# A change to a kernel

A Trainium2 kernel in raw Bass. Each change is traced through the code before it is run; then its result is given, and at the end why.

## The inputs

The reference program's inputs, by name, type and shape:

~~~text
x: float32 [12500, 256]
src: int32 [200000]
dst: int32 [200000]
edge_attr_3: float32 [200000, 3]
L0_gnn_W: float32 [256, 256]
L0_gnn_a_src: float32 [8, 32]
L0_gnn_a_dst: float32 [8, 32]
L0_gnn_edge_W: float32 [256, 3]
L0_gnn_edge_b: float32 [256]
L0_gnn_bias: float32 [256]
L0_mix_Wqkv: float32 [768, 256]
L0_mix_ln1_g: float32 [256]
L0_mix_ln1_b: float32 [256]
L0_mix_W1: float32 [256, 256]
L0_mix_b1: float32 [256]
L0_mix_W2: float32 [256, 256]
L0_mix_b2: float32 [256]
L0_mix_ln2_g: float32 [256]
L0_mix_ln2_b: float32 [256]
L0_ffn_Wr: float32 [256, 8]
L0_ffn_br: float32 [8]
L0_ffn_W1: float32 [8, 256, 512]
L0_ffn_b1: float32 [8, 512]
L0_ffn_W2: float32 [8, 512, 256]
L0_ffn_b2: float32 [8, 256]
L0_ffn_gamma: float32 [256]
L0_ffn_beta: float32 [256]
~~~

## The kernel

This version passes the check below. Parts that the changes do not touch are left out, as marked.

~~~python
import concourse.bass as bass
from concourse import mybir
from contextlib import ExitStack
F32 = mybir.dt.float32
# ... lines 5 to 10 stand in the diff
AX = mybir.AxisListType
P = 128
N = 12500
C = 256
H = 8
D = C // H
KC = C // P
NW = -(-N // P)
NP = NW * P
E = 200000
EF = 4
CH = 16
TC = -(-E // (P * CH))
T = TC * CH
EP = T * P
CE = TC * P
GT = 4
GP = 16
CX = C + H
RB = 3
R = 4
LAG = 2
BIG = 1.0e30
XP = 8
FF = 512
# ... lines 36 to 38 left out
UE = 4
BL = 7
NB = NW // BL
STEPS = -(-(T // GT + NW - 1) // UE) * UE
def run(eng, count, unroll, body, tail=0, times=1):
    wide = unroll * times
    for s in range(wide):
        body(s, s % unroll, s // unroll)
    turns = (count - wide - tail) // wide
    with eng.Fori(0, turns) as it:
        for k in range(wide):
            body(it * wide + (wide + k), k % unroll, it * times + (times + k // unroll))
    for s in range((turns + 1) * wide, count):
        body(s, s % unroll, s // unroll)
def since(s, n):
    return not isinstance(s, int) or s >= n
class Link:
    def __init__(self, eng, sem, s=0, each=0):
        self.eng, self.sem, self.base, self.each, self.n = eng, sem, s * each, each, 0
    def __call__(self, ins):
        ins.then_inc(self.sem, 1)
        self.n += 1
        assert not self.each or self.n <= self.each, (self.n, self.each)
        self.eng.wait_ge(self.sem, self.base + self.n)
class Phase:
# ... lines 64 to 70 left out
    def sb(self, name, shape, dt=F32):
        return self.ctx.enter_context(self.nc.sbuf_tensor(f"{self.name}_{name}", shape, dt))
    def ps(self, name, shape, dt=F32):
        return self.ctx.enter_context(self.nc.psum_tensor(f"{self.name}_{name}", shape, dt))
    def sem(self, name):
        s = self.ctx.enter_context(self.nc.semaphore(f"{self.name}_{name}"))
        self.nums.append(s)
        return s
    def block(self):
        self.ctx.callback(self.clear)
        return self.ctx.enter_context(self.nc.Block())
# ... lines 82 to 84 left out
    def sems(self, name, n):
        return [self.sem(f"{name}{k}") for k in range(n)]
def rows(dram, i, n=P):
    return dram[bass.ds(i * n, n), :]
def fold_attention_weights(nc, t, r):
    with Phase(nc, "fold") as f:
# ... lines 91 to 94 left out
        loaded, diag_ready, wa_ready, done = (f.sem(s) for s in ("loaded", "diag", "wa", "done"))
        block = f.block()
        @block.sync
        def _(sp):
            sp.dma_start(r.ident[:, :], t["c_ident"]).then_inc(loaded, 16)
            sp.dma_start(r.jrow[:, :], t["c_jrow"]).then_inc(loaded, 16)
            sp.dma_start(r.jcol[:, :], t["c_jcol"]).then_inc(loaded, 16)
# ... lines 102 to 108 left out
        def _(dve):
            dve.wait_ge(loaded, 8 * 16)
            for k in range(KC):
                for side in range(2):
                    nc.vector.tensor_scalar(a_diag[:, k, side, :], r.headsel[:, k * H:(k + 1) * H],
                                            a_col[:, k, side:side + 1], None, ALU.mult).then_inc(diag_ready, 1)
            dve.wait_ge(wa_ready, 1)
            nc.vector.tensor_copy(r.wall[:, :, 0:H], wa[:, :, 0:H]).then_inc(done, 1)
            nc.vector.tensor_copy(r.wall[:, :, CX:CX + H], wa[:, :, H:2 * H]).then_inc(done, 1)
        @block.tensor
        def _(pe):
            pe.wait_ge(diag_ready, 4)
            for k in range(KC):
                for j in range(KC):
                    last = nc.tensor.matmul(wa[:, k, :], w_nat[:, j, k * P:(k + 1) * P], a_diag[:, j, :, :],
                                            start=(j == 0), stop=(j == KC - 1))
            last.then_inc(wa_ready, 1)
def make_steps(nc, t, r, ph, tiles=GT, count=STEPS):
# ... lines 127 to 129 left out
    with Phase(nc, "steps") as f:
# ... lines 131 to 142 left out
        acc = f.ps("acc", [P, 2, 512])
        loaded, link_s, begun_s, acc_s, starts_s, laid = (
            f.sem(s) for s in ("loaded", "link", "begun", "acc", "starts", "laid"))
        block = f.block()
        @block.sync
        def _(sp):
            sp.dma_start(raw[:, :], t["last"]).then_inc(loaded, 16)
            sp.dma_start(sidx[:, :], t["c_sidx"]).then_inc(loaded, 16)
            sp.dma_start(gcol[:, :], t["c_gcol"]).then_inc(loaded, 16)
            sp.wait_ge(loaded, 48)
            sp.wait_ge(starts_s, 1)
            sp.dma_start(t["d_start"].rearrange("(w c) -> w c", c=chunks), start_int[:, :]).then_inc(laid, 16)
            sp.wait_ge(laid, 16)
            sp.dma_start(ph.start[:, :], t["d_start"][None, :]).then_inc(laid, 16)
            sp.wait_ge(laid, 32)
        @block.vector
        def _(dve):
            link = Link(dve, link_s)
# ... lines 161 to 166 left out
                nc.vector.tensor_scalar(begun[:, c, :], sidx[0:NW, :], start[:, c:c + 1], None,
                                        ALU.is_ge).then_inc(begun_s, 1)
            dve.wait_ge(acc_s, 1)
            for a in range(2):
                link(nc.vector.tensor_scalar(gs[:, a * half:(a + 1) * half], acc[:, a, 0:half],
                                             float(groups - 1), None, ALU.min))
            link(nc.vector.tensor_tensor(ws[:, :], sidx[:, :], gs[:, :], ALU.subtract))
            link(nc.vector.tensor_scalar(wc[:, :], ws[:, :], float(NW - 1), None, ALU.min))
            link(nc.vector.tensor_copy(ph.g_int[:, :], gs[:, :]))
            link(nc.vector.tensor_copy(ph.w_int[:, :], wc[:, :]))
# ... lines 177 to 183 stand in the diff
            for a in range(2):
                for c in range(chunks):
                    last = nc.tensor.matmul(acc[:, a, 0:half], ones[:, :], begun[:, c, a * half:(a + 1) * half],
                                            start=(c == 0), stop=(c == chunks - 1))
            last.then_inc(acc_s, 1)
def rstd_of(nc, link, var, v, a, y):
    link(nc.vector.tensor_scalar(v, var, LN_EPS, None, ALU.add))
    link(nc.vector.tensor_scalar(y.bitcast(I32), v.bitcast(I32), -0.5, float(0x5F3759DF), ALU.mult, ALU.add))
    for _ in range(3):
        link(nc.vector.tensor_tensor(a, y, y, ALU.mult))
        link(nc.vector.scalar_tensor_tensor(a, a, -0.5, v, ALU.mult, ALU.mult))
        link(nc.vector.scalar_tensor_tensor(y, a, 1.5, y, ALU.add, ALU.mult))
class Stats:
# ... lines 197 to 204 left out
    def close(self, dve, link, hold, u, last):
        link(last)
        dve.sem_inc(hold, 1)
# ... lines 208 to 211 left out
    def hand_over(self, dve, link, hold, u, last, var_s):
        link(last)
        dve.sem_inc(hold, 1)
# ... lines 215 to 227 left out
def node_pass(nc, t, r):
    with Phase(nc, "node") as f:
# ... lines 230 to 237 left out
        ex = f.sb("ex", [P, 2, 2, C])
# ... lines 239 to 241 left out
        off = f.sb("off", [P, 2, C])
# ... lines 243 to 249 left out
        x_in = f.sems("x_in", 2)
        stored = f.sems("stored", 2)
        (w_in, xn_s, xT_s, xTc_s, mm_s, h_s, h_hi_s, h_lo_s, neg_s, exp_s, k_s, v_s, kv_used, link_s, zero_s,
         sum_s) = (f.sem(s) for s in (
             "w_in", "xn", "xT", "xTc", "mm", "h", "h_hi", "h_lo", "neg", "exp", "k", "v", "kv_used",
             "link", "zero", "sum"))
        off_in, off_s, xb_s, var_s, rstd_s, pool_link = (
            f.sem(s) for s in ("off_in", "off", "xb", "var", "rstd", "pool_link"))
        block = f.block()
        @block.sync
        def _(sp):
            sp.dma_start(off[:, 0, :], t["be2"].broadcast_to([P, C])).then_inc(off_in, 16)
            sp.dma_start(off[:, 1, :], t["bias"].broadcast_to([P, C])).then_inc(off_in, 16)
# ... lines 263 to 283 left out
        def _(dve):
            nc.vector.memset(zero[:, :], 0.0).then_inc(zero_s, 1)
            def normal(m, u, b, blocks=None):
                if blocks is not None:
                    dve.wait_ge(rstd_s, blocks)
                nc.vector.tensor_scalar(xn[:, u, b, :], x[:, u, b, :], stats.mean(u, b), stats.scale(u, b),
                                        ALU.subtract, ALU.mult).then_inc(xn_s, 1)
# ... lines 291 to 295 left out
            def leave(m, w, u, b):
# ... lines 297 to 303 left out
                dve.wait_ge(exp_s, m + 1)
# ... lines 305 to 307 left out
                nc.vector.tensor_tensor(hsp[:, u, b, 1, :], h[:, u, b, 0:C + H], hsp[:, u, b, 0, :].bitcast(F32),
                                        ALU.subtract).then_inc(h_lo_s, 1)
# ... lines 310 to 329 left out
            for c in range(KC):
                nc.vector.tensor_tensor(r.kvbd[:, c, 0:P], p_sum[:, c, 0:P], r.headmask[:, :], ALU.mult).then_inc(link_s, 1)
                nc.vector.tensor_scalar(r.kvbd[:, c, P:P + 4], r.headsel[:, 0:4], p_sum[:, c, P:P + 1], None,
                                        ALU.mult).then_inc(link_s, 1)
        @block.gpsimd
        def _(pool):
            pool.wait_ge(off_in, 32)
            nc.gpsimd.tensor_tensor(off[:, 0, :], off[:, 0, :], off[:, 1, :], ALU.add).then_inc(off_s, 1)
# ... lines 338 to 340 left out
            def body(i, u, turn):
                pool.wait_ge(var_s, i + 1)
                stats.pool_close(Link(pool, pool_link, i, 1), u, r.power, rstd_s)
                pool.wait_ge(x_in[u], turn * 16 + 16)
                if since(i, 2):
                    pool.wait_ge(stored[u], turn * 80)
                pool.sem_inc(r.pool_hold, 1)
                for b in range(BL):
                    nc.gpsimd.tensor_tensor(xb[:, u, b, :], x[:, u, b, :], off[:, 0, :], ALU.add).then_inc(xb_s, 1)
            run(pool, NB, 2, body)
        @block.scalar
        def _(act):
            def turned(m, w):
                act.wait_ge(xT_s, m + 1)
                nc.scalar.copy(xnT[:, w, :], p_t[:, w, :]).then_inc(xTc_s, 1)
# ... lines 356 to 427 left out
def mixer(nc, t, r):
# ... lines 429 to 433 left out
    with Phase(nc, "mix") as f:
        w1 = f.sb("w1", [P, KC, C])
        w2 = f.sb("w2", [P, KC, C])
# ... lines 437 to 439 left out
        one = f.sb("one", [1, P])
# ... lines 441 to 463 left out
        block = f.block()
# ... lines 465 to 482 left out
            def body(i, u, turn):
                if not isinstance(i, int) or i + 2 < NB:
                    sp.wait_ge(yx_s, i * BL + BL)
                    load(i + 2, u)
                if since(i, 2):
                    sp.wait_ge(o_s, i * BL - BL)
                    sp.dma_start(block_rows(t["d_x1"], i - 2), o[:, u, :, :]).then_inc(stored[u], 16)
                sp.dma_start(x[:, u, :, :], block_rows(t["d_xb"], i)).then_inc(x_in[u], 16)
# ... lines 491 to 580 left out
        def _(pool):
# ... lines 582 to 598 left out
            def body(i, u, turn):
                for b in range(BL):
# ... lines 601 to 607 left out
                    if since(i, 1):
                        if b == 1:
                            close(stats2, var2_s, rstd2_s, 2 * i, i - 1, 1 - u)
                            pool.wait_ge(x_in[1 - u], (turn + u) * 16)
                            pool.sem_inc(r.pool_hold, 1)
# ... lines 613 to 628 left out
        def _(act):
            act.wait_ge(ready, 3 + KC)
            def turned(n, w):
                act.wait_ge(xT_s, n + 1)
                nc.scalar.copy(x1T[:, w, :], p_x[:, w, 0:C]).then_inc(xTc_s, 1)
# ... lines 634 to 657 left out
        def _(pe):
# ... lines 659 to 680 left out
            def inner(n, w):
# ... lines 682 to 713 left out
def edge_scores(nc, t, r, ph, al):
    W = GT * P
    with Phase(nc, "score") as f:
        hw = f.sb("hw", [P, UE, 2, CX], F32R)
        dstb = f.sb("dstb", [P, UE, W], I16)
        ea = f.sb("ea", [3 * EF, UE, W], F32R)
        mt = f.sb("mt", [P, UE, W], F32R)
# ... lines 721 to 730 left out
        ins = f.sems("ins", UE)
        gat, kept = f.sems("gat", RB), f.sems("kept", RB)
        w_in, src_in, mt_s, enc_s, hd_s, rel_s, pr_s, ad_s, red_s, add_s, ring_s, as_s, link_s = (f.sem(s) for s in (
            "w_in", "src_in", "mt", "enc", "hd", "rel", "pr", "ad", "red", "add", "ring", "as", "link"))
        block = f.block()
        PAIRS = GT // 2
        @block.sync
        def _(sp):
            sp.dma_start(src[:, :], t["src_col"]).then_inc(src_in, 16)
            sp.dma_start(ew[:, :].bitcast(F32), t["d_ew"]).then_inc(w_in, 16)
            def body(s, u, turn):
                if since(s, UE):
                    sp.wait_ge(hd_s, (s - UE) * PAIRS + PAIRS)
                g = sp.value_load(ph.g_int[0:1, bass.ds(s, 1)], min_val=0, max_val=T // GT - 1)
                w = sp.value_load(ph.w_int[0:1, bass.ds(s, 1)], min_val=0, max_val=NW - 1)
                sp.dma_start(hw[:, u, :, :].bitcast(F32), rows(t["d_hw"], w).rearrange("p (a c) -> p a c", a=2)).then_inc(ins[u], 16)
                sp.dma_start(dstb[:, u, :], t["dst_row"][:, bass.ds(g * W, W)].broadcast_to([P, W])).then_inc(ins[u], 16)
                sp.dma_start(ea[:, u, :].bitcast(F32), t["d_ea"][:, bass.ds(g * W, W)]).then_inc(ins[u], 16)
            run(sp, STEPS, UE, body, times=3)
            for u in range(UE):
                sp.wait_ge(ins[u], 48 * (STEPS // UE))
        @block.gpsimd
        def _(pool):
            last_batch = T // GP - 1
            def indices(i, u):
                nc.gpsimd.tensor_copy(sring[:, u, :], src[:, bass.ds(i * GP, GP)]).then_inc(ring_s, 1)
            def take(i, k, turn):
                pool.wait_ge(gat[k], turn * (16 * GP) + 16 * GP)
                pool.sem_inc(r.pool_hold, 1)
                nc.gpsimd.dma_start(t["d_g"][:, bass.ds(i * (GP * CX), GP * CX)],
                                    hg[:, k, :, :].rearrange("p k c -> p (k c)")).then_inc(kept[k], 16)
                nc.gpsimd.tensor_copy(al[:, bass.ds(i * (GP * H), GP * H)].rearrange("p (k h) -> p k h", h=H),
                                      hg[:, k, :, C:CX]).then_inc(as_s, GP // GT)
            def body(i, u, turn):
                k = u % RB
                pool.wait_ge(ring_s, i + 1)
                pool.sem_inc(r.pool_hold, 1)
                if since(i, RB):
                    pool.wait_ge(kept[k], (turn * 2 + u // RB) * 16)
                    pool.sem_inc(r.pool_hold, 1)
                    pool.wait_ge(as_s, i * (GP // GT) - (RB - 1) * (GP // GT))
                    pool.sem_inc(r.pool_hold, 1)
                for j in range(GP):
                    if j == GP // 2:
# ... lines 775 to 777 left out
                        if not isinstance(i, int) or i < last_batch:
                            indices(i + 1, (u + 1) % 2)
                    nc.gpsimd.indirect_dma_start(hg[:, k, j, :], None, t["d_h"][:, :],
                                                 bass.IndirectOffsetOnAxis(sring[:, u % 2, j:j + 1], 0)).then_inc(gat[k], 16)
            pool.wait_ge(src_in, 16)
            indices(0, 0)
            run(pool, T // GP, 2 * RB, body, tail=(T // GP) % (2 * RB))
            take(last_batch, last_batch % RB, last_batch // RB)
            for k in range(RB):
                pool.wait_ge(kept[k], 16 * -(-(T // GP - k) // RB))
        @block.vector
        def _(dve):
# ... lines 790 to 797 stand in the diff
                dve.wait_ge(ad_s, s * PAIRS + PAIRS)
                nc.vector.tensor_tensor(red[:, v, :], red[:, v, :], ad[:, v, :], ALU.add).then_inc(link_s, 1)
            def add(s, u):
                g = dve.value_load(ph.g_int[0:1, bass.ds(s, 1)], min_val=0, max_val=T // GT - 1)
                dve.wait_ge(link_s, s + 1)
                if since(s, 1):
                    dve.wait_ge(add_s, s)
                dve.sem_inc(r.hold, 1)
                dve.wait_ge(as_s, g + 1)
                dve.sem_inc(r.hold, 1)
                sl = al[:, bass.ds(g * (GT * H), GT * H)]
                nc.vector.tensor_tensor(sl, sl, red[:, u % 2, :], ALU.add).then_inc(add_s, 1)
            def multiply(s, p):
                m = s * PAIRS + p
# ... lines 812 to 815 left out
                nc.vector.tensor_tensor(pr[:, p, :].rearrange("p (k c) -> p k c", k=2),
                                        rel[:, p, :].rearrange("p (k c) -> p k c", k=2), p_hd[:, p, :, H:CX],
                                        ALU.mult).then_inc(pr_s, 1)
            def body(s, u, turn):
                v = u % 2
                if not isinstance(s, int) or s < STEPS - 1:
                    onehot(s + 1, (u + 1) % UE, turn + (u == UE - 1))
                for p in range(PAIRS):
# ... lines 824 to 826 left out
                for p in range(PAIRS):
                    m = s * PAIRS + p
                    dve.wait_ge(pr_s, m + 1)
                    nc.vector.tensor_reduce(red[:, v, p * 2 * H:(p + 1) * 2 * H],
                                            pr[:, p, :].rearrange("p (h d) -> p h d", d=D), AX.X, ALU.add).then_inc(red_s, 1)
# ... lines 832 to 836 left out
        def _(act):
            def destination(s, v, p):
                m = s * PAIRS + p
                act.wait_ge(pr_s, m + 1)
                if since(s, 2):
                    act.wait_ge(link_s, s - 1)
                nc.scalar.copy(ad[:, v, p * 2 * H:(p + 1) * 2 * H].rearrange("p (k h) -> p k h", k=2),
                               p_hd[:, p, :, 0:H]).then_inc(ad_s, 1)
            def body(s, u, turn):
                for p in range(PAIRS):
                    m = s * PAIRS + p
                    if since(s, 1):
                        destination(s - 1, (u - 1) % 2, p)
                    act.wait_ge(enc_s, m + 1)
                    if since(s, 1):
                        act.wait_ge(pr_s, m - 1)
                    nc.scalar.activation(rel[:, p, :], p_enc[:, p, :], ACT.Relu).then_inc(rel_s, 1)
            run(act, STEPS, UE, body, times=3)
            for p in range(PAIRS):
                destination(STEPS - 1, (STEPS - 1) % 2, p)
        @block.tensor
        def _(pe):
            pe.wait_ge(w_in, 16)
            def body(s, u, turn):
                v = u % 2
                pe.wait_ge(ins[u], turn * 48 + 48)
                pe.wait_ge(mt_s, s + 1)
                for p in range(PAIRS):
                    m = s * PAIRS + p
                    if since(s, 1):
                        pe.wait_ge(rel_s, m - 1)
                    for k in range(2):
                        e = slice((2 * p + k) * P, (2 * p + k + 1) * P)
                        last = nc.tensor.matmul(p_enc[:, p, k * C:(k + 1) * C], ea[:, u, e], ew[:, :],
                                                start=True, stop=True)
                    last.then_inc(enc_s, 1)
                    if since(s, 1):
                        pe.wait_ge(ad_s, m - 1)
                    for k in range(2):
                        e = slice((2 * p + k) * P, (2 * p + k + 1) * P)
                        for part in range(2):
                            last = nc.tensor.matmul(p_hd[:, p, k, 0:CX], mt[:, u, e], hw[:, u, part, :],
# ... lines 879 to 1018 stand in the diff
        hg = f.sb("hg", [P, R, GT, CX])
        x = f.sb("x", [P, 2, GT, CX])
        mm = f.sb("mm", [P, 2, GT, P])
        p_o = f.ps("p_o", [P, UE, 512])
        gat = f.sems("gat", R)
        dst_in, landed, x_s, den_s, m_s, o_s, acc_s = (
            f.sem(s) for s in ("dst_in", "landed", "x", "den", "m", "o", "acc"))
        block = f.block()
        G = T // GT
        @block.sync
        def _(sp):
            sp.dma_start(dst[:, :], t["dst_col"]).then_inc(dst_in, 16)
            def land(g, k, turn):
                sp.wait_ge(gat[k], turn * 16 + 16)
                sp.sem_inc(landed, 1)
            def body(g, k, turn):
                if since(g, LAG):
                    land(g - LAG, (k - LAG) % R, turn - 1 if k < LAG else turn)
                if since(g, R):
                    begin = sp.value_load(ph.start[0:1, bass.ds(g - R + 1, 1)], min_val=1, max_val=STEPS)
                    sp.wait_ge(x_s, begin)
                sp.dma_start(hg[:, k, :, :].rearrange("p k c -> p (k c)"),
                             t["d_g"][:, bass.ds(g * (GT * CX), GT * CX)]).then_inc(gat[k], 16)
            run(sp, G, R, body)
            for g in range(G - LAG, G):
                land(g, g % R, g // R)
            sp.wait_ge(dst_in, 16)
        @block.vector
        def _(dve):
            nc.vector.memset(acc[:, :, :], 0.0).then_inc(acc_s, 1)
            dve.wait_ge(dst_in, 16)
            def add(s, u):
                w = dve.value_load(ph.w_int[0:1, bass.ds(s, 1)], min_val=0, max_val=NW - 1)
# ... lines 1052 to 1055 left out
            def body(s, u, turn):
# ... lines 1057 to 1060 left out
                nc.vector.scalar_tensor_tensor(mm[:, v, :, :], r.jrow[:, None, :].broadcast_to([P, GT, P]),
                                               ph.w_node[:, bass.ds(s, 1)],
                                               dst[:, bass.ds(g * GT, GT), None].broadcast_to([P, GT, P]),
                                               ALU.add, ALU.is_equal).then_inc(m_s, 1)
                dve.wait_ge(landed, g + 1)
                dve.sem_inc(r.hold, 1)
                eg = ex[:, bass.ds(g * (GT * H), GT * H)].rearrange("p (k h) -> p k h", h=H)
                rows_g = hg[:, bass.ds(g & (R - 1), 1), :, 0:C].rearrange("p a k (h d) -> p (a k) h d", d=D)
                nc.vector.tensor_tensor(x[:, v, :, 0:C].rearrange("p k (h d) -> p k h d", h=H), rows_g,
                                        eg[:, :, :, None].broadcast_to([P, GT, H, D]), ALU.mult).then_inc(x_s, 1)
# ... lines 1071 to 1076 left out
        def _(act):
            def body(s, u, turn):
                g = act.value_load(ph.g_int[0:1, bass.ds(s, 1)], min_val=0, max_val=G - 1)
                if since(s, 2):
                    act.wait_ge(o_s, s - 1)
                nc.scalar.copy(x[:, u % 2, :, C:CX],
                               ex[:, bass.ds(g * (GT * H), GT * H)].rearrange("p (k h) -> p k h", h=H)).then_inc(den_s, 1)
            run(act, STEPS, UE, body, times=3)
# ... lines 1085 to 1098 left out
def node_update(nc, t, r, acc, spare):
    with Phase(nc, "upd") as f:
# ... lines 1101 to 1109 left out
        x1_in, stored = f.sems("x1_in", 2), f.sems("stored", 2)
        mul_s, x2_s, xf_s, xT_s, xTc_s, link_s, st_link, zero_s, mean_s, var_s, rstd_s, pool_link = (
            f.sem(s) for s in ("mul", "x2", "xf", "xT", "xTc", "link", "st_link", "zero", "mean", "var",
                               "rstd", "pool_link"))
        block = f.block()
        @block.sync
        def _(sp):
            def load(i, u):
                sp.dma_start(x1[:, u, :, :], block_rows(t["d_x1"], i)).then_inc(x1_in[u], 16)
            def store(i, u):
                sp.wait_ge(xTc_s, i * BL + BL)
                sp.sem_inc(r.hold, 1)
                sp.dma_start(t["d_xfT"][:, :, bass.ds(i * (BL * P), BL * P)], xfT[:, u, :, :]).then_inc(stored[u], 16)
            def body(i, u, turn):
                if not isinstance(i, int) or i + 2 < NB:
                    sp.wait_ge(x2_s, i * BL + BL)
                    load(i + 2, u)
                if since(i, 1):
                    store(i - 1, 1 - u)
# ... lines 1129 to 1136 left out
        def _(dve):
            nc.vector.memset(zero[:, :], 0.0).then_inc(zero_s, 1)
            tile = lambda n: acc[:, bass.ds(n, 1), 0:C].rearrange("p a c -> p (a c)")
            def divide(i, u):
# ... lines 1141 to 1144 left out
                for b in range(BL):
                    ab = acc[:, bass.ds(i * BL + b, 1), 0:C].rearrange("p a (h d) -> p (a h) d", h=H)
                    nc.vector.tensor_tensor(ab, ab, den[:, u, b, :, None].broadcast_to([P, H, D]),
                                            ALU.mult).then_inc(mul_s, 1)
            def look(i, u):
                for b in range(BL):
                    dve.wait_ge(x2_s, i * BL + b + 1)
                    dve.sem_inc(r.hold, 1)
                    last = stats.take(u, b, tile(i * BL + b))
                stats.hand_over(dve, Link(dve, st_link, i, 1), r.hold, u, last, var_s)
            def normal(i, u):
# ... lines 1156 to 1158 left out
                dve.sem_inc(r.hold, 1)
                nc.vector.tensor_copy(r.mu[:, bass.ds(i * BL, BL)], stats.mv[:, u, :, 0])
                nc.vector.tensor_copy(r.rs[:, bass.ds(i * BL, BL)], stats.rstd[:, u, :])
                for b in range(BL):
                    nc.vector.tensor_scalar(xf[:, u, b, :], tile(i * BL + b), stats.mean(u, b), stats.scale(u, b),
                                            ALU.subtract, ALU.mult).then_inc(xf_s, 1)
            def body(i, u, turn):
                if not isinstance(i, int) or i + 1 < NB:
                    divide(i + 1, 1 - u)
                look(i, u)
                if since(i, 1):
                    normal(i - 1, 1 - u)
# ... lines 1171 to 1174 left out
            nc.vector.tensor_scalar(r.mean[:, :], p_m[:, :], 1.0 / N, None, ALU.mult).then_inc(zero_s, 1)
        @block.gpsimd
        def _(pool):
            def body(i, u, turn):
                pool.wait_ge(x1_in[u], turn * 16 + 16)
                pool.sem_inc(r.pool_hold, 1)
                for b in range(BL):
                    pool.wait_ge(mul_s, i * BL + b + 1)
                    x2 = acc[:, bass.ds(i * BL + b, 1), 0:C].rearrange("p a c -> p (a c)")
                    nc.gpsimd.tensor_tensor(x2, x2, x1[:, u, b, :], ALU.add).then_inc(x2_s, 1)
                pool.wait_ge(var_s, i + 1)
                stats.pool_close(Link(pool, pool_link, i, 1), u, r.power, rstd_s)
            run(pool, NB, 2, body)
        @block.scalar
        def _(act):
            def body(i, u, turn):
                for b in range(BL):
                    act.wait_ge(xT_s, i * BL + b + 1)
                    if b == 0 and since(i, 2):
                        act.wait_ge(stored[u], turn * 16)
                    nc.scalar.copy(xfT[:, u, :, b * P:(b + 1) * P],
                                   p_x[:, (u * BL + b) % 2, 0:C].rearrange("p (k n) -> p k n", k=KC)).then_inc(xTc_s, 1)
            run(act, NB, 2, body)
# ... lines 1198 to 1217 left out
def route(nc, t, r, q):
    with Phase(nc, "route") as f:
        wr = f.sb("wr", [P, KC, XP])
        row = lambda n, w=XP: f.sb(n, [1, w])
        br, io, lg, ex, rw, big, sc, eq, pick, r2 = (row(n) for n in ("br", "io", "lg", "ex", "rw", "big", "sc", "eq", "pick", "r2"))
        s1, idx, top, tw = row("s1", 2), row("idx", 2), row("top", 2), row("tw", 2)
        idx_i = f.sb("idx_i", [1, 2], I32)
        one = f.sb("one", [1, P])
# ... lines 1226 to 1229 left out
        w_in, e_in, l_s, x_s, a_s, i_s, tw_s, pw_s, link_s = (
            f.sem(s) for s in ("w_in", "e_in", "l", "x", "a", "i", "tw", "pw", "link"))
        block = f.block()
# ... lines 1233 to 1248 left out
        def _(dve):
# ... lines 1250 to 1252 left out
            def exp():
# ... lines 1254 to 1286 left out
            dve.sem_inc(i_s, 1)
            link(V.tensor_copy(lg[:, 0:2], top[:, :]))
            softmax(tw[:, :], 2)
            dve.sem_inc(tw_s, 1)
# ... lines 1291 to 1299 left out
        def _(act):
            for n in range(3):
                act.wait_ge(x_s, n + 1)
                nc.scalar.activation(ex[:, :], lg[:, :], ACT.Exp).then_inc(a_s, 1)
        @block.tensor
        def _(pe):
            pe.wait_ge(w_in, 48)
            for c in range(KC):
                last = nc.tensor.matmul(p_l[:, :], r.mean[:, c:c + 1], wr[:, c, :], start=(c == 0), stop=(c == KC - 1))
            last.then_inc(l_s, 1)
            pe.wait_ge(tw_s, 1)
            nc.tensor.matmul(p_w[:, :], one[:, :], tw[:, :], start=True, stop=True).then_inc(pw_s, 1)
def experts(nc, t, r, q, acc, spare):
# ... lines 1313 to 1316 left out
    with Phase(nc, "ffn") as f:
# ... lines 1318 to 1324 left out
        xT_in = f.sems("xT_in", 2)
        stored = f.sems("stored", 2)
        f_s, h_s, y_s, sum_s, norm_s, o_s, xf_s, xfb_s, st_link, norm_link = (f.sem(s) for s in (
            "f", "h", "y", "sum", "norm", "o", "xf", "xfb", "st_link", "norm_link"))
        block = f.block()
# ... lines 1330 to 1338 left out
            def body(i, u, turn):
                if since(i, 2):
                    sp.wait_ge(f_s, i * J - J)
                load(i, u)
                if since(i, 2):
                    store(i - 2, u)
# ... lines 1345 to 1385 left out
            def body(i, u, turn):
                for b in range(B):
                    add_b2(i * B + b, u, b)
                if since(i, 1):
                    finish(i - 1, 1 - u)
# ... lines 1391 to 1393 left out
        def _(act):
            def body(i, u, turn):
                if since(i, 2):
                    act.wait_ge(y_s, i - 1)
                for j in range(J):
                    act.wait_ge(f_s, i * J + j + 1)
                    nc.scalar.activation(hT[:, u, j, :], p_f[:, j % 4, 0:B * P], ACT.Gelu,
                                         bias=q.b1[:, j // FK, j % FK:j % FK + 1]).then_inc(h_s, 1)
            run(act, NF, 2, body)
        @block.vector
        def _(dve):
            def normal_x2(i, u):
                if since(i, 2):
                    dve.wait_ge(xfb_s, i * B)
                for b in range(B):
                    n = i * B + b
                    nc.vector.tensor_scalar(xf[:, u, b, :], x2_of(n), r.mu[:, bass.ds(n, 1)], r.rs[:, bass.ds(n, 1)],
                                            ALU.subtract, ALU.mult).then_inc(xf_s, 1)
            def finish(i, u, turn):
# ... lines 1413 to 1420 left out
                dve.sem_inc(r.hold, 1)
                for b in range(B):
                    last = stats.take(u, b, o[:, u, b, :])
                stats.close(dve, Link(dve, st_link, i, 13), r.hold, u, last)
                for b in range(B):
                    last = nc.vector.scalar_tensor_tensor(o[:, u, b, :], o[:, u, b, :], stats.mean(u, b), q.g[:, :],
                                                          ALU.subtract, ALU.mult)
                Link(dve, norm_link, i, 1)(last)
                for b in range(B):
                    nc.vector.scalar_tensor_tensor(o[:, u, b, :], o[:, u, b, :], stats.scale(u, b), q.be[:, :],
                                                   ALU.mult, ALU.add).then_inc(norm_s, 1)
            def body(i, u, turn):
                normal_x2(i, u)
                if since(i, 1):
                    finish(i - 1, 1 - u, turn - 1 if u == 0 else turn)
            run(dve, NF, 2, body)
# ... lines 1437 to 1439 left out
def gps_layer(nc, t):
    with Phase(nc, "all") as f:
        r = Tensors()
        r.ident, r.jrow, r.jcol = f.sb("ident", [P, P]), f.sb("jrow", [P, P]), f.sb("jcol", [P, 1])
        r.headsel, r.valid = f.sb("headsel", [P, KC * H]), f.sb("valid", [P, NW])
        r.hold, r.pool_hold = f.sem("hold"), f.sem("pool_hold")
        r.power = f.sb("power", [P, 2, BL])
        r.kvbd, r.mean = f.sb("kvbd", [P, KC, P + 4]), f.sb("mean", [P, KC])
        with Phase(nc, "lin") as g:
            r.wall = g.sb("wall", [P, KC, C + 2 * H])
            r.headmask = g.sb("headmask", [P, P])
            split_edge_features(nc, t)
            fold_attention_weights(nc, t, r)
# ... lines 1453 to 1478 stand in the diff
    with Phase(nc, "split") as f:
        x = f.sb("x", [P, L])
        hi = f.sb("hi", [P, L], F32R)
        lo = f.sb("lo", [P, L], F32R)
        w = f.sb("w", [EF, C])
        whi = f.sb("whi", [EF, C], F32R)
        wlo = f.sb("wlo", [EF, C], F32R)
        x_in, hi_s, lo_s, out_s = (f.sem(s) for s in ("x_in", "hi", "lo", "out"))
        block = f.block()
# ... lines 1488 to 1502 left out
        def _(act):
            act.wait_ge(x_in, 32)
            nc.scalar.copy(whi[:, :], w[:, :]).then_inc(hi_s, 1)
            nc.scalar.copy(hi[:, :], x[:, :]).then_inc(hi_s, 1)
        @block.vector
        def _(dve):
            dve.wait_ge(hi_s, 2)
            nc.vector.tensor_tensor(wlo[:, :], w[:, :], whi[:, :].bitcast(F32), ALU.subtract).then_inc(lo_s, 1)
            nc.vector.tensor_tensor(lo[:, :], x[:, :], hi[:, :].bitcast(F32), ALU.subtract).then_inc(lo_s, 1)
def kernel(**inputs):
# ... lines 1513 to 1517 left out
    turn = lambda v: np.ascontiguousarray(v.T)
    src = np.pad(a["src"], (0, EP - E))
    dst = np.pad(a["dst"], (0, EP - E), constant_values=NP - 1)
    head = np.arange(C) // D
# ... lines 1522 to 1571 left out
~~~

## The check

Each version is built for the chip and then run in the instruction-level simulator with its race detector on. The run must end, and the outputs must be finite and agree with the reference within bounds. A version can fail by a data race, a semaphore race, a deadlock, NaN or inf, wrong values, a read of memory that it has not written, or a refusal by the build. The simulator fills memory that was never written with NaN and refuses most reads of bytes that still belong to an earlier tile. The race detector takes semaphore waits and drains, with what follows from them, as order. Queue order serves between TensorE's matmuls and transposes, except in the row-tile case below; on another engine it does not order a compute instruction's write after an earlier compute instruction's read, whatever the distance. It also counts as data races, when nothing orders them, two engines on one PSUM bank and 32-partition quadrant, reads included; two matmuls from different row tiles of one tiling mode into one bank and quadrant; and two Pool instructions in which different Q7 cores both read or both write the same 16 partitions, the cores being counted from each operand's start partition. A wait on an engine's compute instruction covers its earlier compute instructions. Most reads of SBUF or PSUM bytes last written under another tensor's name are refused, padding included.

## Change 1, to the kernel above

~~~diff
--- before.py
+++ after.py
@@ -5,6 +5,7 @@
 I32 = mybir.dt.int32
 I16 = mybir.dt.int16
 U32 = mybir.dt.uint32
+BF16 = mybir.dt.bfloat16
 F32R = mybir.dt.float32r
 ALU = mybir.AluOpType
 ACT = mybir.ActivationFunctionType
@@ -177,7 +178,6 @@
             link(nc.vector.tensor_scalar(ph.w_node[:, :], ws[:, :], float(P), None, ALU.mult))
             link(nc.vector.tensor_copy(start_int[:, :], start[:, :]))
             dve.sem_inc(starts_s, 1)
-            link(nc.vector.tensor_scalar(ph.j_node[:, :], ph.w_node[:, :], r.jcol[:, 0:1], None, ALU.add))
         @block.tensor
         def _(pe):
             pe.wait_ge(begun_s, chunks)
@@ -790,8 +790,8 @@
             nc.vector.memset(al[:, CE:CE + 4], 0.0)
             def onehot(s, u, turn):
                 dve.wait_ge(ins[u], turn * 48 + 48)
-                nc.vector.tensor_scalar(mt[:, u, :], dstb[:, u, :], ph.j_node[:, bass.ds(s, 1)], None,
-                                        ALU.is_equal).then_inc(mt_s, 1)
+                nc.vector.tensor_scalar(mt[:, u, :], dstb[:, u, :], ph.w_node[:, bass.ds(s, 1)], r.jcol[:, 0:1],
+                                        ALU.subtract, ALU.is_equal).then_inc(mt_s, 1)
             def finish(s, u):
                 v = u % 2
                 dve.wait_ge(red_s, s * PAIRS + PAIRS)
@@ -879,140 +879,150 @@
                                                     start=(part == 0), stop=(part == 1))
                     last.then_inc(hd_s, 1)
             run(pe, STEPS, UE, body, times=3)
-def edge_softmax(nc, t, r, al):
+def edge_softmax(nc, t, r, al, ex):
+    cols = lambda b: slice(b * 2, b * 2 + 2) if isinstance(b, int) else bass.ds(b * 2, 2)
     by_pair = lambda x, b: x[:, 0:T * H].rearrange("p (c b h) -> p c b h", c=CH, h=H)[:, :, bass.ds(b * 2, 2), :] \
         .rearrange("p c b h -> p b c h")
-    PIECE = CE // 8
+    PAIRS = TC // 2
+    NPC = 7
+    PIECE = CE // NPC
+    PB = PAIRS // NPC
     with Phase(nc, "soft") as f:
         a = f.sb("a", [P, CE])
-        db = f.sb("db", [P, CE + 4])
-        pen, ex = al, al
-        slot = f.sb("slot", [P, 2, 2, P])
-        back = f.sb("back", [P, 2, 2 * P])
-        trash = f.sb("trash", [P, 2, PIECE])
-        ends = f.sb("ends", [P, 2])
-        inner = f.sb("inner", [P, 1])
+        pen = f.sb("pen", [P, CE + 4], BF16)
+        tail = f.sb("tail", [P, CE], BF16)
+        slot = tail[:, 0:8 * P].bitcast(F32).rearrange("p (u b n) -> p u b n", u=2, b=2)
+        best = al
+        ends = f.sb("ends", [P, 4])
+        firstf = f.sb("firstf", [P, 2])
+        whole = f.sb("whole", [P, 1])
         srow = f.sb("srow", [1, 2, P])
-        crow = f.sb("crow", [1, P + H])
-        carry = f.sb("carry", [P, 1])
+        crow = r.kvbd[0:1, :, 0:P]
+        carry = f.sb("carry", [P, 2])
         one = f.sb("one", [1, 1])
         p_a = f.ps("p_a", [P, 2, 512])
         p_e = f.ps("p_e", [P, 2, 512])
-        p_row = f.ps("p_row", [1, 2, P])
-        p_c = f.ps("p_c", [P, 1])
-        link_s, slot_s, turned, got = (f.sem(s) for s in ("t_link", "t_slot", "t_turned", "t_got"))
-        with nc.Block() as block:
-            @block.vector
-            def _(dve):
-                def body(b, u, turn):
-                    link = Link(dve, link_s, b, 1)
-                    o = slot[:, u, :, :].rearrange("p b (c h) -> p b c h", h=H)
-                    if since(b, 2):
-                        dve.wait_ge(turned, b - 1)
-                    link(nc.vector.tensor_copy(o, by_pair(al, b)))
-                    nc.vector.scalar_tensor_tensor(slot[:, u, :, :], slot[:, u, :, :], 0.2, slot[:, u, :, :],
-                                                   ALU.mult, ALU.max).then_inc(slot_s, 1)
-                run(dve, TC // 2, 2, body)
-            @block.tensor
-            def _(pe):
-                def body(b, u, turn):
-                    pe.wait_ge(slot_s, b + 1)
-                    if since(b, 2):
-                        pe.wait_ge(got, b - 1)
-                    for k in range(2):
-                        last = nc.tensor.transpose(p_a[:, u, k * P:(k + 1) * P], slot[:, u, k, :], r.ident[:, :])
-                    last.then_inc(turned, 1)
-                run(pe, TC // 2, 2, body)
-            @block.scalar
-            def _(act):
-                def body(b, u, turn):
-                    act.wait_ge(turned, b + 1)
-                    nc.scalar.copy(a[:, bass.ds(b * (2 * P), 2 * P)], p_a[:, u, 0:2 * P]).then_inc(got, 1)
-                run(act, TC // 2, 2, body)
-        dst_in, link_s, rows_s, row_ps, carry_ps, crow_s = (
-            f.sem(s) for s in ("dst_in", "s_link", "s_rows", "s_row_ps", "s_carry_ps", "s_crow"))
-        with nc.Block() as block:
-            @block.sync
-            def _(sp):
+        p_row = f.ps("p_row", [1, 4, P])
+        p_c = f.ps("p_c", [P, 2])
+        dst_in = f.sems("dst_in", NPC)
+        (slot_s, turned, got, pen_s, tail_s, flat_s, link_s, rows_s, row_ps, crow_s, carry_ps, diff_s, exp_s, back_s, kept_s) = (
+            f.sem(s) for s in ("slot", "turned", "got", "pen", "tail", "flat", "link", "rows", "row_ps", "crow", "carry_ps",
+                               "diff", "exp", "back", "kept"))
+        di = ex[:, :].bitcast(I32)
+        block = f.block()
+        @block.sync
+        def _(sp):
+            for j in range(NPC):
+                n = PIECE + (2 if j == NPC - 1 else 0)
                 for c in range(CH):
-                    sp.dma_start(db[c * H:(c + 1) * H, 0:CE + 2].bitcast(I32),
-                                 t["dst_ext"][0:1, c * CE:c * CE + CE + 2].broadcast_to([H, CE + 2])).then_inc(dst_in, 16)
-                sp.wait_ge(dst_in, 16 * CH)
-            @block.vector
-            def _(dve):
-                link = Link(dve, link_s)
-                dve.wait_ge(dst_in, 16 * CH)
-                di = db[:, :].bitcast(I32)
-                link(nc.vector.memset(one[:, :], 1.0))
-                link(nc.vector.tensor_tensor(pen[:, 0:CE + 1], di[:, 0:CE + 1], di[:, 1:CE + 2], ALU.not_equal))
-                link(nc.vector.tensor_scalar(pen[:, 0:CE + 1], pen[:, 0:CE + 1], -BIG, None, ALU.mult))
-                def sweep(data, out, shift, reverse, n):
-                    step = slice(None, None, -1) if reverse else slice(None)
-                    state = -BIG
-                    for j in (range(7, -1, -1) if reverse else range(8)):
-                        a0 = j * PIECE
-                        o = trash[:, j % 2, :]
-                        link(nc.vector.tensor_tensor_scan(o[:, step], pen[:, shift + a0:shift + a0 + PIECE][:, step],
-                                                          data[:, a0:a0 + PIECE][:, step], state, ALU.add, ALU.max))
-                        state = o[:, 0:1] if reverse else o[:, PIECE - 1:PIECE]
-                    link(nc.vector.tensor_copy(ends[:, 0:1], state))
-                    link(nc.vector.tensor_tensor(ends[:, 1:2], inner[:, :], pen[:, 0:1] if shift == 0 else pen[:, CE:CE + 1],
-                                                 ALU.min))
-                    nc.vector.memset(crow[:, :], -BIG).then_inc(rows_s, 1)
-                    dve.wait_ge(rows_s, n)
-                    dve.wait_ge(row_ps, n)
-                    link(nc.vector.tensor_copy(srow[:, :, :], p_row[:, :, :]))
-                    for h in range(H):
-                        own = srow[:, 0, h:P:H][:, step]
-                        through = srow[:, 1, h:P:H][:, step]
-                        o = (crow[:, h:P:H] if reverse else crow[:, h + H:P + H:H])[:, step]
-                        link(nc.vector.tensor_tensor_scan(o, through, own, -BIG, ALU.add, ALU.max))
-                    dve.sem_inc(crow_s, 1)
-                    dve.wait_ge(carry_ps, n)
-                    link(nc.vector.tensor_copy(carry[:, :], p_c[:, :]))
-                    link(nc.vector.tensor_tensor_scan(out[:, 0:CE][:, step], pen[:, shift:shift + CE][:, step],
-                                                      data[:, 0:CE][:, step], carry[:, 0:1], ALU.add, ALU.max))
-                link(nc.vector.tensor_reduce(inner[:, :], pen[:, 1:CE], AX.X, ALU.min))
-                sweep(a, db, 0, False, 1)
-                sweep(db, db, 1, True, 2)
-                link(nc.vector.tensor_tensor(a[:, :], a[:, :], db[:, 0:CE], ALU.subtract))
-            @block.tensor
-            def _(pe):
-                for n in (1, 2):
-                    pe.wait_ge(rows_s, n)
-                    for k in range(2):
-                        last = nc.tensor.transpose(p_row[:, k, :], ends[:, k:k + 1], r.ident[:, :])
-                    last.then_inc(row_ps, 1)
-                    pe.wait_ge(crow_s, n)
-                    off = 0 if n == 1 else H
-                    nc.tensor.matmul(p_c[:, :], crow[:, off:off + P], one[:, :], start=True, stop=True).then_inc(carry_ps, 1)
-        exp_s, turned, got = (f.sem(s) for s in ("e_exp", "e_turned", "e_got"))
-        with nc.Block() as block:
-            @block.scalar
-            def _(act):
-                def body(b, u, turn):
-                    if since(b, 2):
-                        act.wait_ge(turned, b - 1)
-                    nc.scalar.activation(back[:, u, :], a[:, bass.ds(b * (2 * P), 2 * P)], ACT.Exp).then_inc(exp_s, 1)
-                run(act, TC // 2, 2, body)
-            @block.tensor
-            def _(pe):
-                def body(b, u, turn):
-                    pe.wait_ge(exp_s, b + 1)
-                    if since(b, 2):
-                        pe.wait_ge(got, b - 1)
-                    for k in range(2):
-                        last = nc.tensor.transpose(p_e[:, u, k * P:(k + 1) * P], back[:, u, k * P:(k + 1) * P],
-                                                   r.ident[:, :])
-                    last.then_inc(turned, 1)
-                run(pe, TC // 2, 2, body)
-            @block.vector
-            def _(dve):
-                def body(b, u, turn):
-                    dve.wait_ge(turned, b + 1)
-                    nc.vector.tensor_copy(by_pair(ex, b), p_e[:, u, 0:2 * P].rearrange("p (b c h) -> p b c h", b=2, h=H)
-                                          ).then_inc(got, 1)
-                run(dve, TC // 2, 2, body)
+                    sp.dma_start(di[c * H:(c + 1) * H, j * PIECE:j * PIECE + n],
+                                 t["dst_ext"][0:1, c * CE + j * PIECE:c * CE + j * PIECE + n].broadcast_to([H, n])
+                                 ).then_inc(dst_in[j], 16)
+            for j in range(NPC):
+                sp.wait_ge(dst_in[j], 16 * CH)
+        @block.gpsimd
+        def _(pool):
+            pool.wait_ge(flat_s, 2)
+            pool.wait_ge(turned, PAIRS)
+            nc.gpsimd.tensor_scalar(tail[:, :], di[:, 1:CE + 1], firstf[:, 1:2], -BIG, ALU.is_lt, ALU.mult
+                                    ).then_inc(tail_s, 1)
+        @block.tensor
+        def _(pe):
+            def there(b, u, turn):
+                pe.wait_ge(slot_s, b + 1)
+                if since(b, 2):
+                    pe.wait_ge(got, b - 1)
+                for k in range(2):
+                    last = nc.tensor.transpose(p_a[:, u, k * P:(k + 1) * P], slot[:, u, k, :], r.ident[:, :])
+                last.then_inc(turned, 1)
+            run(pe, PAIRS, 2, there)
+            pe.wait_ge(rows_s, 2)
+            for k in range(4):
+                last = nc.tensor.transpose(p_row[:, k, :], ends[:, k:k + 1], r.ident[:, :])
+            last.then_inc(row_ps, 1)
+            pe.wait_ge(crow_s, 1)
+            for k in range(2):
+                last = nc.tensor.matmul(p_c[:, k:k + 1], crow[:, k, :], one[:, :], start=True, stop=True)
+            last.then_inc(carry_ps, 1)
+            def home(b, u, turn):
+                pe.wait_ge(exp_s, b + 1)
+                if since(b, 2):
+                    pe.wait_ge(kept_s, b - 1)
+                for k in range(2):
+                    last = nc.tensor.transpose(p_e[:, u, k * P:(k + 1) * P], a[:, (b * 2 + k) * P:(b * 2 + k + 1) * P], r.ident[:, :])
+                last.then_inc(back_s, 1)
+            for b in range(PAIRS):
+                home(b, b % 2, b // 2)
+        @block.scalar
+        def _(act):
+            def there(b, u, turn):
+                act.wait_ge(turned, b + 1)
+                nc.scalar.copy(a[:, bass.ds(b * (2 * P), 2 * P)], p_a[:, u, 0:2 * P]).then_inc(got, 1)
+            run(act, PAIRS, 2, there)
+            def keep(b, u):
+                act.wait_ge(back_s, b + 1)
+                nc.scalar.copy(by_pair(ex, b), p_e[:, u, 0:2 * P].rearrange("p (b c h) -> p b c h", b=2, h=H)
+                               ).then_inc(kept_s, 1)
+            for b in range(PAIRS):
+                u = b % 2
+                if b % PB == 0:
+                    act.wait_ge(diff_s, b // PB + 1)
+                w = a[:, b * 2 * P:(b + 1) * 2 * P]
+                nc.scalar.activation(w, w, ACT.Exp).then_inc(exp_s, 1)
+                if b >= 1:
+                    keep(b - 1, 1 - u)
+            keep(PAIRS - 1, (PAIRS - 1) % 2)
+        @block.vector
+        def _(dve):
+            link = Link(dve, link_s)
+            link(nc.vector.memset(one[:, :], 1.0))
+            def rectify(b, u, turn):
+                if since(b, 2):
+                    dve.wait_ge(turned, b - 1)
+                for k in range(2):
+                    w = al[:, 0:T * H].rearrange("p (c b h) -> p c b h", c=CH, h=H)[:, :, bass.ds(b * 2 + k, 1), :] \
+                        .rearrange("p c b h -> p (c b) h")
+                    last = nc.vector.scalar_tensor_tensor(slot[:, u, k, :].rearrange("p (c h) -> p c h", h=H), w, 0.2, w,
+                                                          ALU.mult, ALU.max)
+                last.then_inc(slot_s, 1)
+            run(dve, PAIRS, 2, rectify)
+            for j in range(NPC):
+                dve.wait_ge(dst_in[j], 16 * CH)
+            nc.vector.tensor_copy(firstf[:, 0:1], di[:, 1:2]).then_inc(flat_s, 1)
+            nc.vector.tensor_copy(firstf[:, 1:2], di[:, CE:CE + 1]).then_inc(flat_s, 1)
+            link(nc.vector.tensor_tensor(pen[:, 0:CE + 1], di[:, 0:CE + 1], di[:, 1:CE + 2], ALU.not_equal))
+            link(nc.vector.tensor_scalar(pen[:, 0:CE + 1], pen[:, 0:CE + 1], -BIG, None, ALU.mult))
+            dve.wait_ge(flat_s, 2)
+            link(nc.vector.tensor_scalar(whole[:, :], firstf[:, 0:1], firstf[:, 1:2], -BIG, ALU.not_equal, ALU.mult))
+            dve.wait_ge(got, PAIRS)
+            state = -BIG
+            link(nc.vector.tensor_tensor_scan(best[:, 0:CE], pen[:, 0:CE], a[:, :], state, ALU.add, ALU.max))
+            link(nc.vector.tensor_copy(ends[:, 0:1], best[:, CE - 1:CE]))
+            link(nc.vector.tensor_tensor_scan(best[:, 0:CE][:, ::-1], pen[:, 1:CE + 1][:, ::-1], best[:, 0:CE][:, ::-1],
+                                              state, ALU.add, ALU.max))
+            nc.vector.tensor_copy(ends[:, 1:2], best[:, 0:1]).then_inc(rows_s, 1)
+            nc.vector.tensor_tensor(ends[:, 2:3], whole[:, :], pen[:, 0:1], ALU.min).then_inc(rows_s, 1)
+            nc.vector.tensor_tensor(ends[:, 3:4], whole[:, :], pen[:, CE:CE + 1], ALU.min).then_inc(rows_s, 1)
+            link(nc.vector.memset(crow[:, :, :], -BIG))
+            dve.wait_ge(row_ps, 1)
+            link(nc.vector.tensor_copy(srow[:, :, :], p_row[:, 0:2, :]))
+            for side, step in ((0, slice(None)), (1, slice(None, None, -1))):
+                for h in range(H):
+                    giver, taker = (slice(h, P - H, H), slice(h + H, P, H)) if side == 0 else (slice(h + H, P, H), slice(h, P - H, H))
+                    link(nc.vector.tensor_tensor_scan(crow[:, side, taker][:, step], p_row[:, 2 + side, giver][:, step],
+                                                      srow[:, side, giver][:, step], -BIG, ALU.add, ALU.max))
+            dve.sem_inc(crow_s, 1)
+            dve.wait_ge(carry_ps, 1)
+            link(nc.vector.tensor_tensor(carry[:, 0:1], p_c[:, 0:1], pen[:, 0:1], ALU.add))
+            link(nc.vector.tensor_tensor(carry[:, 1:2], p_c[:, 1:2], pen[:, CE:CE + 1], ALU.add))
+            head = pen[:, 0:CE]
+            link(nc.vector.tensor_scalar(head, di[:, 1:CE + 1], firstf[:, 0:1], -BIG, ALU.not_equal, ALU.mult))
+            dve.wait_ge(tail_s, 1)
+            for j in range(NPC):
+                w = slice(j * PIECE, (j + 1) * PIECE)
+                link(nc.vector.scalar_tensor_tensor(best[:, w], head[:, w], carry[:, 0:1], best[:, w], ALU.add, ALU.max))
+                link(nc.vector.scalar_tensor_tensor(best[:, w], tail[:, w], carry[:, 1:2], best[:, w], ALU.add, ALU.max))
+                nc.vector.tensor_tensor(a[:, w], a[:, w], best[:, w], ALU.subtract).then_inc(diff_s, 1)
 def edge_sums(nc, t, r, ph, ex, acc):
     with Phase(nc, "sum") as f:
         dst = f.sb("dst", [P, T], I32)
@@ -1453,26 +1463,28 @@
             node_pass(nc, t, r)
         mixer(nc, t, r)
         with Phase(nc, "edge") as g:
-            al = g.sb("al", [P, CE + 4])
+            ex = g.sb("ex", [P, CE + 4])
             steps = Tensors()
             steps.g_int, steps.w_int = g.sb("g_int", [P, STEPS], I32), g.sb("w_int", [P, STEPS], I32)
-            steps.w_node, steps.j_node = g.sb("w_node", [P, STEPS]), g.sb("j_node", [P, STEPS])
+            steps.w_node = g.sb("w_node", [P, STEPS])
             steps.start = g.sb("start", [1, T // GT], I32)
             make_steps(nc, t, r, steps)
-            edge_scores(nc, t, r, steps, al)
-            edge_softmax(nc, t, r, al)
+            with Phase(nc, "scores") as k:
+                al = k.sb("al", [P, CE + 4])
+                edge_scores(nc, t, r, steps, al)
+                edge_softmax(nc, t, r, al, ex)
             with Phase(nc, "acc") as k:
                 acc = k.sb("acc", [P, NW, C + H])
-                edge_sums(nc, t, r, steps, al, acc)
+                edge_sums(nc, t, r, steps, ex, acc)
                 r.mu, r.rs = k.sb("mu", [P, NW]), k.sb("rs", [P, NW])
-                node_update(nc, t, r, acc, al)
+                node_update(nc, t, r, acc, ex)
                 q = Tensors()
-                q.w1 = al[:, 0:2 * KC * FF].rearrange("p (e k n) -> p e k n", e=2, k=KC)
-                q.w2 = al[:, 2 * KC * FF:4 * KC * FF].rearrange("p (e k n) -> p e k n", e=2, n=C)
+                q.w1 = ex[:, 0:2 * KC * FF].rearrange("p (e k n) -> p e k n", e=2, k=KC)
+                q.w2 = ex[:, 2 * KC * FF:4 * KC * FF].rearrange("p (e k n) -> p e k n", e=2, n=C)
                 q.b1, q.b2 = k.sb("b1", [P, 2, FF // P]), k.sb("b2", [P, C])
                 q.g, q.be = k.sb("g", [P, C]), k.sb("be", [P, C])
                 route(nc, t, r, q)
-                experts(nc, t, r, q, acc, al[:, 4 * KC * FF:CE])
+                experts(nc, t, r, q, acc, ex[:, 4 * KC * FF:CE])
 def split_edge_features(nc, t):
     A = P // EF
     L = EP // A
~~~

### Trace

1. The diff, hunk by hunk.
- `BF16` is added.
- `make_steps` loses the `j_node` write.
- `onehot` compares `dstb - w_node` with `r.jcol`, using two pointer scalars.
- `edge_softmax` becomes one block on five engines. New buffers are `pen` and `tail` (bf16), `slot` as a view of `tail`, `best = al`, `di` as a view of `ex`, `ends` [P,4], `firstf`, `whole`, `crow` as a view of `r.kvbd`, and `carry` [P,2]. PSUM holds `p_a`, `p_e`, `p_row` [1,4,P] and `p_c` [P,2]. There are 22 semaphores.
- `gps_layer` gives `ex` the long life and puts `al` in the phase "scores".
- Numbers: TC = 98, T = 1568, CE = 12544, PAIRS = 49, PIECE = 1792, PB = 7.

2. `onehot`: is the match the same? Formerly dst == w_node + j; now (dst − w_node) == j. Node ids stay at most 12543, exact in fp32. Both pointer scalars are fp32, and the Trainium skill's VectorE page requires two [P,1] scalars to share a dtype. `w_node` is still written under a `link` in `make_steps`. This holds.

3. Space in "soft", in bytes.
- The large buffers are `ex` 50192, `al` 50192, `a` 50176, `pen` 25096 and `tail` 25088, together 200744.
- STEPS = 492 gives 3 × 1968 = 5904 for the step tables, and `start` takes 1568.
- The printed long-lived tensors (`ident`, `jrow`, `jcol`, `headsel`, `valid`, `power`, `kvbd`, `mean`) take 512+512+4+64+392+56+1056+8 = 2604.
- The small local ones take `ends` 16, `firstf` 8, `whole` 4, `srow` 1024, `carry` 8 and `one` 4, together 1064.
- The total is 211884, against about 212,800. That leaves about 900, and rounding each tensor to 32 bytes would cost about 300. It fits on these lines.

4. PSUM: `p_a` takes two banks, `p_e` two, `p_row` exactly 2048 bytes and `p_c` the next bank. That is six of eight, with no bank shared between names.

5. First stage. For b = 0 and 1, VectorE writes `slot`. At b = 2 it waits `turned >= 1`; at b = 48, `turned >= 47`, so the slot of b − 2 has been read. PE waits `slot_s >= b+1` and `got >= b-1`, and ACT waits `turned >= b+1`. `run` with 49 and unroll 2 does s = 0,1, then 23 turns, then s = 48. Both the slots and the banks of `p_a` are ordered.

6. `tail` shares bytes with `slot`. Does Pool overwrite a slot still being read? `pool.wait_ge(turned, PAIRS)` requires all 49 pairs of transposes complete, and each follows its `slot_s`. Closed. Its inputs `di` and `firstf[:, 1:2]` are covered by `pool.wait_ge(flat_s, 2)`, since VectorE waits every `dst_in[j]` at 256 before those copies.

7. `di` shares bytes with `ex`. Does `keep` overwrite dst values still needed? The last readers are `head` on VectorE (linked) and `tail` on Pool (`dve.wait_ge(tail_s, 1)`). Both precede the first `diff_s`, and ACT waits `diff_s` before any Exp, hence before any `back_s` and `keep`. The DMA pieces cover columns 0 to 12545 without overlap, and the deepest read is index CE+1 = 12545.

8. `best = al`: the forward scan overwrites what `rectify` read. `dve.wait_ge(got, PAIRS)` reaches back through `turned` and `slot_s` to the last `rectify`, so the write after read is ordered. The reverse scan works in place after a `link`.

9. `ends` and `p_row`. Four columns are produced. Column 0 goes under `link`. The others are:
`nc.vector.tensor_copy(ends[:, 1:2], best[:, 0:1]).then_inc(rows_s, 1)`, giving 1;
`nc.vector.tensor_tensor(ends[:, 2:3], ...).then_inc(rows_s, 1)`, giving 2;
`nc.vector.tensor_tensor(ends[:, 3:4], ...).then_inc(rows_s, 1)`, giving 3.
PE has `pe.wait_ge(rows_s, 2)` and then transposes `ends[:, k:k+1]` for k = 0 to 3. Does 2 cover column 3? The value 2 is reached when the write of column 2 completes; the write of column 3 is the following instruction and brings 3.

10. Could another wait order column 3 before the k = 3 transpose? The PE stream before that point waits only on `slot_s`, `got` and `rows_s`. All `slot_s` increments come before the scans, and `got` comes from ACT before them too. The next PE wait, `crow_s`, stands after the four transposes. The link on the `memset` of `crow` is waited on by VectorE only. Nothing orders the write of `ends[:, 3:4]` before its read by PE. The Trainium skill's overview states that engines run in parallel and synchronize only through semaphores, so the PE's three earlier transposes are delay, not order. This is a read-after-write pair without an edge on every schedule.

11. Could it count as a semaphore race instead? All three increments come from one engine, complete in its order, and 2 is always met by the second, so the wait itself is unambiguous. The clear stands at the end of the phase. The unordered thing is the data.

12. Carry. `crow` [1,2,128] is a view of `kvbd` on partition 0; the memset is linked before the scans. Each `giver` and `taker` has 15 elements. The scan takes one input from PSUM and one from SBUF, which is legal. `crow_s` follows the linked scans. The two matmuls write separate columns of `p_c`, and neither accumulates.

13. Last stage. Each 1792-column piece is seven pairs, and ACT waits `diff_s >= b//7 + 1`. Exp in place precedes PE by `exp_s`; `p_e` is reused after `kept_s >= b-1`. The 49 writes of `keep` cover columns 0 to CE−1 of `ex`, which the later phases use. No fault here.

14. Weighing. Space is close but fits, and the aliased buffers are closed by `turned`, `tail_s` and `diff_s`. The remaining fault is the threshold of 2 where three increments guard the transposed columns. If PE ran early it could also read an unwritten column, but the missing order itself holds regardless of timing, so the forecast is a data race on `ends[:, 3:4]` between VectorE and TensorE.

Verdict before the run: it fails with a data race (chance of passing: 4 in 100).

### Result

The version failed with a data race.

~~~text
RaceCondition: Single-core race (core 0)
READ(soft_ends) without proper synchronization with prior op WRITE(soft_ends) which is DVE instruction #5647, but this READ is only synchronized with DVE instructions through #5646.
Prior Instruction I-10531 : DVE TensorTensor out=[dt.float32@soft_ends_set+3:[[4, 128], [1, 1]]] in=[dt.float32@soft_whole_set:[[1, 128], [1, 1]], dt.bfloat16@soft_pen_set+12544:[[12548, 128], [1, 1]]] op=AluOpType.min  update:S[soft_rows]++1
Current Instruction I-10051 :  PE Matmult out=[dt.float32@soft_p_row_set+384:[[512, 1], [1, 128]]] in=[dt.float32@all_ident_set:[[128, 128], [1, 128]], dt.float32@soft_ends_set+3:[[4, 128], [1, 1]]] start_tensor_calc=True stop_tensor_calc=True is_transpose=True tile_size=(128, 32) tile_position=(0, 0)  update:S[soft_row_ps]++1
~~~

## Trying a fix

Steps 9 and 10 found this fault. DVE instruction #5647 writes `soft_ends_set+3`, which is `ends[:, 3:4]`, and brings `rows_s` to 3; PE instruction I-10051 reads that column synchronized only through #5646, because its wait asks for 2. The repair tried here counts the third increment.

~~~diff
--- before.py
+++ after.py
@@ -937,5 +937,5 @@
                 last.then_inc(turned, 1)
             run(pe, PAIRS, 2, there)
-            pe.wait_ge(rows_s, 2)
+            pe.wait_ge(rows_s, 3)
             for k in range(4):
                 last = nc.tensor.transpose(p_row[:, k, :], ends[:, k:k + 1], r.ident[:, :])
~~~

With a threshold of 3 all three `rows_s` increments are counted, and `ends[:, 0:1]` is earlier on the same engine, so the four transposes read finished columns. VectorE reaches 3 before it waits on `row_ps`, so no cycle arises. No space or other count changes. The risk that remains is a fault hidden behind this one, in the carry scans on the `kvbd` view or in the last stage; both appear ordered on the printed lines. Chance of passing: 86 in 100.

The patched version passed the check.

The run confirms that a threshold of 3 satisfies the race detector and that no second fault that the check finds stood behind the first; the patched version was not run on a chip. The patch cures the fault. It gives up only the chance for the four transposes to start before the write of `ends[:, 3:4]` completes, which was never sound for k = 3. Nothing of the change is undone.

## Why change 1 failed

The rule is the message's: a read must be synchronized with the write it depends on, and a wait reaches only the increments it counts and what is ordered before them. The Trainium skill's overview agrees that engines synchronize only through semaphores. Before the change, each sweep raised `rows_s` once, on the `memset` of `crow`, after both columns of `ends` had been written under `link`.

A chip has the same missing order; how often its timing would expose it is not known.

The trace in hindsight. The forecast was right. Steps 9 and 10 decided it, by counting three increments against a threshold of 2 and finding no other wait before the k = 3 transpose. The count of 15 elements in step 12 holds for both `slice(h, P - H, H)` and `slice(h + H, P, H)` with h = 0 to 7. The pass of the patched version bears out, for the simulator, the conclusions of steps 3 to 8, 12 and 13: that the buffers fit, and that the aliasing of `slot` with `tail`, of `best` with `al` and of `di` with `ex` is ordered. Step 3's "about 300" for rounding was an estimate, and the pass shows only that the space suffices.

To carry over. When separate transposes or phases are merged so that one wait now guards several columns, count the increments that the producer attaches to those columns and check that the threshold reaches the last one, or that another wait orders its write before the read.
